# A change to a kernel

A Trainium2 kernel in raw Bass. Each change is traced through the code before it is run; then its result is given, and at the end why.

## The inputs

From the reference program:

~~~python
kernel_name = 'mk_xattn_ffn_d4_seqx_r8_1cff67'
~~~

The reference program's inputs, by name, type and shape:

~~~text
x: float32 [2, 256, 512]
ctx_4096: float32 [2, 512, 512]
mask_BxSxS2_ff0: float32 [2, 256, 512]
mask_SxS2_bk0: bool [256, 512]
L0_xattn_wq: float32 [512, 4096]
L0_xattn_wk: float32 [512, 1024]
L0_xattn_wv: float32 [512, 1024]
L0_xattn_wo: float32 [4096, 512]
L0_ffn_w12: float32 [1024, 512]
L0_ffn_b12: float32 [1024]
L0_ffn_w3: float32 [512, 512]
L0_ffn_b3: float32 [512]
L1_xattn_Wq: float32 [1536, 512]
L1_xattn_Wk: float32 [384, 512]
L1_xattn_Wv: float32 [384, 512]
L1_xattn_Wo: float32 [512, 1536]
L1_ffn_W_base: float32 [512, 512]
L1_ffn_b_base: float32 [512]
L1_ffn_W_router: float32 [8, 512]
L1_ffn_b_router: float32 [8]
L1_ffn_lora_A: float32 [8, 512, 16]
L1_ffn_lora_B: float32 [8, 16, 512]
L2_xattn_Wq: float32 [512, 4096]
L2_xattn_Wk: float32 [512, 512]
L2_xattn_Wv: float32 [512, 512]
L2_xattn_Wo: float32 [4096, 512]
L2_ffn_A: float32 [64, 16, 512]
L2_ffn_B: float32 [64, 512, 16]
L2_ffn_Wr: float32 [64, 512]
L3_xattn_w_q: float32 [512, 512]
L3_xattn_w_k: float32 [128, 512]
L3_xattn_w_v: float32 [128, 512]
L3_xattn_w_out: float32 [512, 512]
L3_ffn_W1: float32 [2048, 512]
L3_ffn_b1: float32 [2048]
L3_ffn_W2: float32 [512, 2048]
L3_ffn_b2: float32 [512]
~~~

## The kernel

This version passes the check below. Parts that the changes do not touch are left out, as marked.

~~~python
from contextlib import ExitStack
import numpy as np
import concourse.bass as bass
from concourse import mybir
ALU = mybir.AluOpType
ACT = mybir.ActivationFunctionType
AX = mybir.AxisListType
F32 = mybir.dt.float32
F32R = mybir.dt.float32r
BF16 = mybir.dt.bfloat16
U8 = mybir.dt.uint8
P = 128
B, SQ, SK, D = 2, 256, 512, 512
T = B * SQ
C = B * SK
DK = D // P
TT = T // P
HG = 4
NEG = -3.0e38
F32_MAX = 3.4028234663852886e38
MAGIC = 12582912.0
FFN_H = 2048
KB = 1024
class Layer:
    def __init__(self, name, groups, hd, self_keys, kv_every, rope):
        self.name, self.groups, self.hd, self.kv_every, self.rope = name, groups, hd, kv_every, rope
        self.self_keys = self_keys
        self.keys = SK + (SQ if self_keys else 0)
        self.kt = self.keys // P
        self.parts = 3 if self_keys else 2
        self.early = 2
        self.kv_tiles = 3 * self.parts
        self.kv_hi = 2 * self.parts
        self.pieces = [(0, 4), (4, 2)] if self_keys else [(0, 4)]
        self.scale = float(hd) ** -0.5
L0 = Layer("l0", 8, 128, False, 1, True)
L1 = Layer("l1", 4, 96, True, 1, False)
L2 = Layer("l2", 8, 128, True, 2, False)
TILES = 2 * B * HG
UNITS = B * HG
PIPE = TILES + 4
# ... lines 42 to 44 left out
def program(nc, A, out):
    ctx = ExitStack()
    with ctx:
# ... lines 48 to 50 left out
        def at(name, shape, dt, kb):
            return nc.alloc_sbuf_tensor_at(name, shape, dt, offset=base + int(kb * KB))
        def sem(name):
            return ctx.enter_context(nc.semaphore(name))
# ... lines 55 to 58 left out
        W = {"q": [at("wq_hi", [P, 4, 512], F32R, 64), at("wq_lo", [P, 4, 512], F32R, 72)],
# ... lines 60 to 63 left out
        RAW = {"q": raw_big, "o": raw_big, "kv": raw_kv}
# ... lines 65 to 70 left out
        one = at("one", [P, 1], F32, 117)
        nmax = at("nmax", [P, TILES], F32, 116.8125)
        rsum = at("rsum", [P, TILES], F32, 116.875)
        rinv = at("rinv", [P, TILES], F32, 116.9375)
        R0 = 117.5
        W["f"] = [at("wf_hi", [P, 4, 512], F32R, R0 + 74), at("wf_lo", [P, 4, 512], F32R, R0 + 82)]
# ... lines 77 to 83 left out
            def take(name, shape, dt):
                nonlocal o
                size = int(np.prod(shape[1:])) * 4
                a = at(f"{l.name}_{name}", shape, dt, o)
                o += size / KB
                return a
# ... lines 90 to 99 left out
        SP = {l.name: attention_space(l) for l in (L0, L1, L2)}
# ... lines 101 to 125 left out
        f1_w = at("f1_w", [P, TT, 8], F32, R0 + 4)
        f1_h = at("f1_h", [P, TT, P], F32, R0 + 5)
        f1_ht = [at("f1_ht_hi", [P, T], F32R, R0 + 7), at("f1_ht_lo", [P, T], F32R, R0 + 9)]
        f2_s = at("f2_s", [P, TT, 64], F32, R0)
        f2_a = at("f2_a", [P, TT, 64], F32, R0 + 1)
        f2_b = at("f2_b", [P, TT, 64], F32, R0 + 2)
        f2_g = at("f2_g", [P, TT, 64], F32, R0 + 3)
        f2_m = at("f2_m", [P, TT, 2, 8], F32, R0 + 4)
        f2_nm = at("f2_nm", [P, TT], F32, R0 + 4.25)
        f2_sum = at("f2_sum", [P, TT], F32, R0 + 4.5)
        f2_r = at("f2_r", [P, TT], F32, R0 + 4.75)
        f2_tok = at("f2_tok", [P, 2, TT, 512], F32, R0 + 5)
        f2_h = [[at(f"f2_h{c}_{n}", [P, 4, T], F32R, R0 + 21 + 16 * c + 8 * j) for j, n in enumerate(("hi", "lo"))]
                for c in range(2)]
        HT = FFN_H // P
        q_w2 = at("q_w2", [P, HT, D], BF16, 32)
        q_nat = [at(f"q_nat{i}", [P, 2048], F32, kb) for i, kb in enumerate((48, 8))]
        q_int = [at(f"q_int{i}", [P, 2048], BF16, kb) for i, kb in enumerate((56, R0 + 84))]
        q_ab = at("q_ab", [P, 4, 512], F32, 48)
        identb = at("identb", [P, P], BF16, 60)
        ones = at("ones", [P, P], F32, 60.25)
        diag4 = at("diag4", [P, 4, P], F32, 62)
        q_b1 = at("q_b1", [P, HT], F32, 61.25)
        q_am = at("q_am", [P, 32], F32, 61.3125)
        q_sw1 = at("q_sw1", [P, HT], F32, 61.4375)
        q_sw2 = at("q_sw2", [P, DK], F32, 61.5)
        q_rs = at("q_rs", [P, 2], F32, 61.53125)
        q_cm = at("q_cm", [P, HT], F32, 61.5625)
        q_mo = at("q_mo", [P, HT], F32, 61.625)
        q_mi = at("q_mi", [P, HT], F32, 61.6875)
        q_tm = at("q_tm", [P, TT], F32, 61.75)
        q_ts = at("q_ts", [P, TT], F32, 61.78125)
        h = at("h", [P, HT, T], F32, R0)
        q_w1 = at("q_w1", [P, DK, FFN_H], BF16, R0 + 32)
        xF = at("xF", [P, DK, T], F32, R0 + 48)
        xq = at("xq", [P, DK, T], BF16, R0 + 56)
        q_amx = at("q_amx", [P, T], F32, R0 + 64)
        q_xm = at("q_xm", [P, DK, T], F32, R0 + 74)
        q_srow = at("q_srow", [P, T], F32, R0 + 66)
        q_rrow = at("q_rrow", [P, T], F32, R0 + 68)
        q_t = at("q_t", [P, 2, 512], F32, R0 + 70)
        hq = at("hq", [P, HT, T], BF16, R0 + 32)
        ho = [at("ho_hi", [P, 8, T], F32R, 16), at("ho_lo", [P, 8, T], F32R, R0 + 48)]
        q_s2row = at("q_s2row", [P, D], F32, R0 + 80)
        q_b2 = at("q_b2", [P, D], F32, R0 + 82)
        ps_s = ctx.enter_context(nc.psum_tensor("ps_s", [P, 4, 512], F32))
        ps_t = [ctx.enter_context(nc.psum_tensor(f"ps_t{i}", [P, 512], F32)) for i in range(3)]
        ps_o = ctx.enter_context(nc.psum_tensor("ps_o", [P, 512], F32))
        turn_banks = [ps_t[0], ps_t[1], ps_t[2], ps_o]
        ring = [ps_s[:, i, :] for i in range(4)]
        s_const = sem("const_in")
        s_x = sem("x_in")
        s_ctx = sem("context_in")
        s_lay = sem("layer_consts_in")
        s_csplit = sem("context_split")
        s_chi = sem("context_hi")
        s_ve = sem("var_eps_ready")
        s_rstd = sem("rstd_ready")
        s_xn = sem("xn_ready")
        w_in = {r: sem(f"w_{r}_in") for r in ("q", "kv", "o", "f")}
        w_rdy = {r: sem(f"w_{r}_split") for r in ("q", "kv", "o", "f")}
        g_full = sem("gemm_tile_full")
        g_hi = sem("gemm_tile_hi_out")
        g_free = sem("gemm_tile_out")
        s_link = sem("dve_chain")
        s_plink = sem("pool_chain")
        s_ra = sem("rotated")
        s_S = sem("scores_ready")
        s_max = sem("max_ready")
        s_exp = sem("probs_ready")
        s_rec = sem("sum_inverse_ready")
        s_scl = [sem("even_probs_normalised"), sem("odd_probs_normalised")]
        s_T = sem("probs_turned")
        s_thi = sem("turned_hi_out")
        s_tlo = sem("turned_lo_out")
        s_pv = sem("attention_out_ready")
        s_ohi = sem("attention_out_hi")
        s_olo = sem("attention_out_lo")
        s_rot = sem("rotation_parts")
        s_swap = sem("halves_swapped")
        s_qk = sem("rotated_operand_ready")
        s_nat = [sem("even_rows_in"), sem("odd_rows_in")]
        s_out = sem("stored")
        class Start:
            def __init__(self, g, hi, tile, piece, unit, q, kv, o):
                self.g, self.hi, self.tile, self.piece, self.unit = g, hi, tile, piece, unit
                self.q, self.kv, self.o = q, kv, o
        counts = {n: 0 for n in ("g", "hi", "tile", "piece", "unit", "q", "kv", "o")}
        START = {}
        def phase(name, **adds):
            START[name] = Start(**counts)
            for k, v in adds.items():
                counts[k] += v
        def attention_counts(l):
            n = l.groups
            kv = n // l.kv_every
            parts = B * (2 if l.self_keys else 1)
            phase(l.name, g=8 * n + 2 * kv * parts, hi=4 * n + kv * parts, tile=n * TILES,
                  piece=n * TILES * len(l.pieces) + kv * parts, unit=n * UNITS, q=n, kv=kv, o=n)
        phase("ln0", g=4, hi=4)
        attention_counts(L0)
        phase("ln1", g=4, hi=4)
        phase("f0", g=8 + 4, hi=0, q=1, o=1)
        phase("ln2", g=4, hi=4)
        attention_counts(L1)
        phase("ln3", g=4, hi=4)
        phase("f1", g=4 + 4 + 1 + 4, hi=1, q=1, kv=1, o=1)
        phase("ln4", g=4, hi=4)
        attention_counts(L2)
        phase("ln5", g=4, hi=4)
        phase("f2", g=1 + 8 + 8 + 4, hi=8, q=2, kv=1, o=1)
        phase("ln6", g=4, hi=4)
        phase("l3", g=2 * (2 + 2 + 2 + 4 + 4), hi=2 * (2 + 2 + 4), q=2, kv=2, o=2)
        phase("ln7", g=4, hi=4)
        phase("f3", q=4, o=4)
        def passes(pe, o, a, b, start, stop):
            pe.matmul(o, a[0], b[0], start=start, stop=False)
            pe.matmul(o, a[0], b[1], start=False, stop=False)
            return pe.matmul(o, a[1], b[0], start=False, stop=stop)
        def planes(t, *index):
            return [p[index] for p in t]
        def load(sp, role, n, src, before, parts=P, cols=512, tiles=4):
            if before is not None:
                sp.wait_ge(w_rdy[before[0]], before[1] * 8)
            sp.dma_start(RAW[role][0:parts, 0:tiles, 0:cols], src).then_inc(w_in[role], 16)
        def split(pool, role, n, used, piece, parts=P, cols=512):
            if piece == 0:
                pool.wait_ge(w_in[role], n * 16 + 16)
                if used is not None:
                    pool.wait_ge(g_full, used)
            w = RAW[role][0:parts, piece, 0:cols]
            hi = W[role][0][0:parts, piece, 0:cols]
            lo = W[role][1][0:parts, piece, 0:cols]
            pool.tensor_tensor(hi, w, one[0:parts, 0:1].to_broadcast([parts, cols]), ALU.mult).then_inc(w_rdy[role], 1)
            pool.wait_ge(w_rdy[role], n * 8 + (2 * piece + 1))
            pool.tensor_tensor(lo, w, hi.bitcast(F32), ALU.subtract).then_inc(w_rdy[role], 1)
        def split_all(pool, role, n, used, parts=P, cols=512):
            for piece in range(4):
                split(pool, role, n, used, piece, parts, cols)
        class Norm:
            def __init__(self, i):
                self.i, self.c = i, START[f"ln{i}"]
            def dve(self, e, link):
                if self.c.g:
                    e.wait_ge(g_free, self.c.g)
                for t in range(TT - 1 if self.c.g else 0, TT):
                    last = e.bn_stats(st[:, t, :], x[:, t, :])
                link(last)
                for t in range(TT):
                    last = e.bn_aggr(mv[:, t, :], st[:, t, :])
                link(last)
                e.tensor_scalar(veps[:, :], mv[:, :, 1], 1e-5, None, ALU.add).then_inc(s_ve, 1)
                e.wait_ge(s_rstd, self.i + 1)
                if self.i:
                    e.wait_ge(g_full, self.c.g)
                for t in range(TT):
                    e.tensor_scalar(xn[:, t, :], x[:, t, :], mv[:, t, 0:1], rstd[:, t:t + 1],
                                    ALU.subtract, ALU.mult).then_inc(s_xn, 1)
                turn_dve(e, self.c.g, self.c.hi, xT, turn_banks)
            def pool(self, e):
                e.wait_ge(s_ve, self.i + 1)
                e.tensor_tensor(rstd[:, :], veps[:, :], mhalf[:, :], ALU.pow).then_inc(s_rstd, 1)
            def pe(self, e):
                e.wait_ge(s_xn, TT * (self.i + 1))
                turn_pe(e, xn, self.c.g, turn_banks)
            def act(self, e):
                turn_act(e, self.c.g, self.c.hi, xT, turn_banks)
        def banks_at(g):
            return [ring[(g + d) % 4] for d in range(4)]
        def turn_pe(e, src, g, banks):
            for d in range(4):
                if g + d > 3:
                    e.wait_ge(g_free, g + d - 3)
                for t in range(TT):
                    mm = e.transpose(banks[d][:, t * P:(t + 1) * P], src[:, t, d * P:(d + 1) * P], ident[:, :])
                mm.then_inc(g_full, 1)
        def hi_act(e, dst, src, g, scale=1.0):
            e.wait_ge(g_full, g + 1)
            e.activation(dst, src, ACT.Copy, scale=scale).then_inc(g_hi, 1)
        def lo_dve(e, dst, hi, src, hin, scale=1.0):
            e.wait_ge(g_hi, hin + 1)
            if scale == 1.0:
                e.tensor_tensor(dst, src, hi.bitcast(F32), ALU.subtract).then_inc(g_free, 1)
                return
            e.scalar_tensor_tensor(out=dst, in0=src, scalar=scale, in1=hi.bitcast(F32),
                                   op0=ALU.mult, op1=ALU.subtract).then_inc(g_free, 1)
        def turn_act(e, g, hi, dst, banks):
            for d in range(4):
                hi_act(e, dst[0][:, d, :], banks[d][:, :], g + d)
        def turn_dve(e, g, hi, dst, banks):
            for d in range(4):
                lo_dve(e, dst[1][:, d, :], dst[0][:, d, :], banks[d][:, :], hi + d)
        class Job:
            def __init__(self, n, kind, g, i, own, end):
                self.n, self.kind, self.g, self.i, self.own, self.end = n, kind, g, i, own, end
                self.width = SQ if own else 512
                self.hi = self.rope = self.stage = None
        ORDER = {
            "l0": ["k1 o0 o1 v1 o2 o3 q0 k0 q1 v0 q2 q3"],
            "l1": ["k1 K1 o0 v1 V1 o1 o2 o3 q0 k0 K0 q1 v0 V0 q2 q3"],
            "l2": ["k1 K1 o0 v1 V1 o1 o2 o3 q0 q1 q2 q3", "o0 o1 o2 o3 q0 q1 k0 K0 q2 v0 V0 q3"],
        }
        FIRST = {"l0": "k0 v0 q0 q1 q2 q3", "l1": "q0 k0 K0 q1 v0 V0 q2 q3", "l2": "q0 k0 K0 q1 v0 V0 q2 q3"}
        class Attention:
            def __init__(self, l, A, first_before, free=None):
                self.free = free
                self.l, self.s, self.c = l, SP[l.name], START[l.name]
                self.wkv, self.wq, self.wo = A[l.name + "_wkv"], A[l.name + "_wq"], A[l.name + "_wo"]
                self.first_before = first_before
                self.kvs = l.groups // l.kv_every
                self.N = l.groups * TILES
                self.place()
            def place(self):
                l = self.l
                self.jobs, self.parts, self.ended, self.values = [], {}, {}, {}
                def job(name, g, slots):
                    kind, i = name[0].lower(), int(name[1])
                    j = Job(len(self.jobs), kind, g, i, name[0].isupper(), slots[-1])
                    self.jobs.append(j)
                    for part, k in enumerate(slots):
                        self.parts.setdefault(k, []).append((j, part))
                    self.ended.setdefault(j.end, []).append(j)
                    if kind == "v":
                        self.values.setdefault((j.end + 2) | 1, []).append(j)
                first = FIRST[l.name].split()
                self.begin = -len(first)
                for n, name in enumerate(first):
                    job(name, 0, [self.begin + n] * 4)
                for g in range(l.groups):
                    order = ORDER[l.name][g % l.kv_every].split()
                    per = len(order) * 4 // TILES
                    kv = g // l.kv_every
                    for n, name in enumerate(order):
                        own = {"q": g + 1, "o": g - 1}.get(name[0], kv + (name[1] == "0"))
                        last = l.groups if name[0] in "qo" else self.kvs
                        if 0 <= own < last:
                            job(name, own, [g * TILES + (4 * n + part) // per for part in range(4)])
                n = self.N
                job("o0", l.groups - 1, [n - 2, n - 2, n - 1, n - 1])
                job("o1", l.groups - 1, [n, n, n + 1, n + 1])
                job("o2", l.groups - 1, [n + 2, n + 2, n + 2, n + 4])
                job("o3", l.groups - 1, [n + 2, n + 2, n + 2, n + 4])
                self.slots = range(self.begin, n + 7)
                his = [j for j in self.jobs if j.kind in "qk"]
                for i, j in enumerate(his):
                    j.hi = i
                    j.rope = i if l.rope else None
                for i, j in enumerate(x for x in self.jobs if x.kind == "v"):
                    j.stage = i
                self.find = {(j.kind, j.g, j.i, j.own): j for j in self.jobs}
                self.piece, self.v_piece, p = {}, {}, 0
                for k in self.slots:
                    for j in self.values.get(k, ()):
                        self.v_piece[j.n] = p
                        p += 1
                    if 0 <= k - 2 < n:
                        for m in range(len(l.pieces)):
                            self.piece[k - 2, m] = p
                            p += 1
                assert len(self.jobs) == 8 * l.groups + 2 * self.kvs * B * (2 if l.self_keys else 1)
            def full(self, j):
                return self.c.g + j.n + 1
            def bank(self, j):
                return (ring[3], ps_t[2][:, :])[j.n % 2]
            def unit_at(self, k):
                return (k - 5) // 2 if k % 2 and 0 <= k - 5 < self.N else None
            def turned(self, tile):
                return self.c.piece + self.piece[tile, len(self.l.pieces) - 1] + 1
            def scores_out(self, k):
                return ring[k % 2] if self.l.rope else \
                    ps_s[:, :, :].rearrange("p a n -> p (a n)")[:, 768 * (k % 2):768 * (k % 2) + 768]
            def key_at(self, k, kk):
                if k % 2 == 0 or not self.l.self_keys:
                    return kk * P
                return kk * P + SQ if kk < 4 else (kk - 4) * P
            def q_planes(self, g):
                return self.s.q[g % 2]
            def o_planes(self, u, hd):
                hh, b = u % HG, u // HG % B
                return [a[0:hd, hh, b * SQ:(b + 1) * SQ] for a in self.s.q[u // UNITS % 2]]
            def qk_tile(self, j, plane):
                hd, sp = self.l.hd, self.s
                if j.kind == "q":
                    return sp.q[j.g % 2][plane][0:hd, j.i, :]
                return sp.k[plane][0:hd, j.i, SK:SK + SQ] if j.own else sp.k[plane][0:hd, j.i, 0:SK]
            def v_tile(self, j, plane):
                lo, hi = (4, 6) if j.own else (0, 4)
                return self.s.v[plane][:, j.i, lo:hi, 0:self.l.hd]
            def v_turned(self, j):
                return ps_t[self.v_piece[j.n] % 2][:, 0:j.width].rearrange("p (t d) -> p t d", d=P)[:, :, 0:self.l.hd]
            def raw_before(self, g):
                return ("q", self.c.q + 1) if g == 0 else ("o", self.c.o + g)
            def sp_first(self, e):
                l, c = self.l, self.c
                load(e, "q", c.q, self.wq[0], self.first_before, cols=HG * l.hd)
                load(e, "kv", c.kv, self.wkv[0], ("kv", c.kv) if c.kv else None, cols=2 * l.hd)
            def sp(self, e):
                l, c = self.l, self.c
                for g in range(l.groups):
                    before = self.raw_before(g)
                    if g + 1 < l.groups:
                        load(e, "q", None, self.wq[g + 1], before, cols=HG * l.hd)
                        before = ("q", c.q + g + 2)
                    kv = g // l.kv_every
                    if g % l.kv_every == 0 and kv + 1 < self.kvs:
                        load(e, "kv", None, self.wkv[kv + 1], ("kv", c.kv + kv + 1), cols=2 * l.hd)
                    load(e, "o", None, self.wo[g], before, parts=l.hd)
            def pool_first(self, e):
                l, c = self.l, self.c
                split_all(e, "kv", c.kv, self.free["kv"], cols=2 * l.hd)
                for piece in range(2):
                    split(e, "q", c.q, self.free["q"], piece, cols=HG * l.hd)
            def pool_second(self, e):
                for piece in range(2, 4):
                    split(e, "q", self.c.q, None, piece, cols=HG * self.l.hd)
            def pool(self, e):
                l, c, sp = self.l, self.c, self.s
                def next_q(g, piece):
                    if g + 1 < l.groups:
                        split(e, "q", c.q + g + 1, self.full(self.find["q", g, 3, False]), piece, cols=HG * l.hd)
                def next_kv(g, piece):
                    kv = g // l.kv_every
                    if g % l.kv_every == 0 and kv + 1 < self.kvs:
                        split(e, "kv", c.kv + kv + 1, self.full(self.find["v", kv, 1, l.self_keys]), piece, cols=2 * l.hd)
                def own_o(g, piece):
                    used = self.full(self.find["o", g - 1, 3, False]) if g else c.g
                    split(e, "o", c.o + g, used, piece, parts=l.hd)
                if not l.rope:
                    for g in range(l.groups):
                        for piece in range(4):
                            next_q(g, piece)
                        for piece in range(4):
                            next_kv(g, piece)
                        for piece in range(4):
                            own_o(g, piece)
                    return
                for k in self.slots:
                    for j in self.ended.get(k - 1, ()):
                        if j.rope is not None:
                            r = j.rope
                            e.wait_ge(g_free, self.full(j))
                            e.wait_ge(s_rot, r + 1)
                            e.tensor_tensor(sp.ra[:, r % 2, :], sp.ra[:, r % 2, :], sp.rb[:, r % 2, :], ALU.add)\
                                .then_inc(s_ra, 1)
                    g, s = k // TILES, k % TILES
                    if not 0 <= k < self.N:
                        continue
                    if 2 <= s < 6:
                        next_q(g, s - 2)
                    if s in (6, 7):
                        next_kv(g, 2 * (s - 6))
                        next_kv(g, 2 * (s - 6) + 1)
                    if s == 8:
                        own_o(g, 0)
                    if s == 12:
                        own_o(g, 1)
                        own_o(g, 2)
                    if s == 13:
                        own_o(g, 3)
            def pe(self, e):
                l, c, sp = self.l, self.c, self.s
                hd = l.hd
                def operand_ready(j):
                    if j.rope is not None:
                        e.wait_ge(s_qk, j.rope + 1)
                    else:
                        e.wait_ge(g_free, self.full(j))
                def project(j, part):
                    o = self.bank(j)
                    if j.n == 0:
                        e.wait_ge(g_free, c.g - 3 + part)
                    elif part == 0:
                        e.wait_ge(g_free, c.g + max(0, j.n - 1))
                    if j.kind == "o":
                        t, u0 = j.i, c.unit + j.g * UNITS
                        if part == 0 and t == 0:
                            e.wait_ge(w_rdy["o"], 8 * (c.o + j.g + 1))
                        if part == 0 and t < 2:
                            e.wait_ge(s_olo, u0 + HG)
                        if t >= 2:
                            e.wait_ge(s_olo, u0 + HG + part + 1)
                        mm = passes(e, o, planes(self.q_planes(j.g), slice(0, hd), part, slice(t * P, (t + 1) * P)),
                                    planes(W["o"], slice(0, hd), part, slice(None)), part == 0, part == HG - 1)
                    elif j.kind == "q":
                        if part == 0 and j.i == 0:
                            e.wait_ge(w_rdy["q"], 8 * (c.q + j.g + 1))
                        mm = passes(e, o[0:hd, :], planes(W["q"], slice(None), part, slice(j.i * hd, (j.i + 1) * hd)),
                                    planes(xT, slice(None), part, slice(0, T)), part == 0, part == DK - 1)
                    else:
                        if part == 0:
                            e.wait_ge(w_rdy["kv"], 8 * (c.kv + j.g + 1))
                            e.wait_ge(s_csplit, DK)
                        c0 = hd if j.kind == "v" else 0
                        src, lo = (xT, j.i * SQ) if j.own else (cT, j.i * SK)
                        mm = passes(e, o[0:hd, 0:j.width], planes(W["kv"], slice(None), part, slice(c0, c0 + hd)),
                                    planes(src, slice(None), part, slice(lo, lo + j.width)), part == 0, part == DK - 1)
                    if part == 3:
                        mm.then_inc(g_full, 1)
                def scores(k):
                    g, i = k // TILES, k % TILES
                    u, qt = i // 2, i % 2
                    b, hh = u // HG, u % HG
                    if b == 0 and qt == 0:
                        operand_ready(self.find["q", g, hh, False])
                    if i % 8 == 0 and g % l.kv_every == 0:
                        operand_ready(self.find["k", g // l.kv_every, b, False])
                        if l.self_keys:
                            operand_ready(self.find["k", g // l.kv_every, b, True])
                    q = planes(self.q_planes(g), slice(0, hd), hh, slice(b * SQ + qt * P, b * SQ + (qt + 1) * P))
                    o = self.scores_out(k)
                    if k >= 2:
                        e.wait_ge(s_max if l.rope else s_exp, c.tile + k - 1)
                    at = self.key_at(k, 0)
                    mm = passes(e, o[:, at:at + SK], q, planes(sp.k, slice(0, hd), b, slice(0, SK)), True, True)
                    if l.self_keys:
                        if k >= 1:
                            e.wait_ge(s_exp, c.tile + k)
                        at = self.key_at(k, 4)
                        mm = passes(e, o[:, at:at + SQ], q, planes(sp.k, slice(0, hd), b, slice(SK, SK + SQ)), True, True)
                    mm.then_inc(s_S, 1)
                def take_turn_bank(p):
                    if p >= 2:
                        e.wait_ge(s_tlo, c.piece + p - 1)
                    return ps_t[p % 2]
                def turn(k):
                    e.wait_ge(s_scl[k % 2], (c.tile + k) // 2 + 1)
                    for m, (k0, nk) in enumerate(l.pieces):
                        o = take_turn_bank(self.piece[k, m])
                        for kk in range(nk):
                            at = self.key_at(k, k0 + kk)
                            mm = e.transpose(o[:, kk * P:(kk + 1) * P], sp.p[:, k % 3, at:at + P], ident[:, :])
                        mm.then_inc(s_T, 1)
                def turn_values(j):
                    o = take_turn_bank(self.v_piece[j.n])
                    e.wait_ge(g_free, self.full(j))
                    for t in range(j.width // P):
                        mm = e.transpose(o[:, t * P:t * P + hd], xn[0:hd, j.stage % 4, t * P:(t + 1) * P], ident[0:hd, 0:hd])
                    mm.then_inc(s_T, 1)
                def attend(u):
                    b = u // HG % B
                    if u % UNITS % HG == 0 and u // UNITS % l.kv_every == 0:
                        for own in range(2 if l.self_keys else 1):
                            j = self.find["v", u // UNITS // l.kv_every, b, own == 1]
                            e.wait_ge(s_tlo, c.piece + self.v_piece[j.n] + 1)
                    e.wait_ge(s_tlo, self.turned(2 * u + 1))
# ... lines 571 to 576 left out
                for k in self.slots:
# ... lines 578 to 581 left out
                    for j in self.values.get(k, ()):
                        turn_values(j)
                    for j, part in self.parts.get(k, ()):
                        project(j, part)
                    if 0 <= k - 2 < self.N:
                        turn(k - 2)
            def act(self, e):
                l, c, sp = self.l, self.c, self.s
                hd = l.hd
                def turned_hi(k):
                    u, qt = k // 2, k % 2
                    if qt == 0 and u >= 2:
                        e.wait_ge(s_pv, c.unit + u - 1)
                    for m, (k0, nk) in enumerate(l.pieces):
                        p = self.piece[k, m]
                        e.wait_ge(s_T, c.piece + p + 1)
                        e.activation(sp.pt[u % 2][0][:, k0:k0 + nk, qt * P:(qt + 1) * P],
                                     ps_t[p % 2][:, 0:nk * P].rearrange("p (k q) -> p k q", q=P), ACT.Copy).then_inc(s_thi, 1)
                for k in self.slots:
# ... lines 601 to 610 left out
                    if 0 <= k - 1 < self.N and k % 2:
                        e.wait_ge(s_rec, c.tile + k)
                        pr = sp.p[:, (k - 1) % 3, :]
                        e.activation(pr, pr, ACT.Copy, scale=rinv[:, (k - 1) % TILES:(k - 1) % TILES + 1]).then_inc(s_scl[0], 1)
                    for j in self.ended.get(k - 1, ()):
                        if j.rope is None and j.kind in "qk":
# ... lines 617 to 619 left out
                    if 0 <= k < self.N:
                        i = k % TILES
                        e.wait_ge(s_max, c.tile + k + 1)
                        e.activation(sp.p[:, k % 3, :], sp.p[:, k % 3, :] if l.rope else self.scores_out(k), ACT.Exp,
# ... lines 624 to 637 left out
            def dve(self, e, link):
                l, c, sp = self.l, self.c, self.s
                hd = l.hd
                def largest(k):
                    g, i = k // TILES, k % TILES
                    b, qt = i // (2 * HG), i % 2
                    e.wait_ge(s_S, c.tile + k + 1)
                    if l.rope:
                        if k >= 3:
                            e.wait_ge(s_T, self.turned(k - 3))
                        e.tensor_tensor_reduce(out=sp.p[:, k % 3, :], in0=self.scores_out(k), in1=sp.mask[:, 2 * b + qt, :],
                                               scale=-1.0, scalar=F32_MAX, op0=ALU.add, op1=ALU.min,
                                               accum_out=nmax[:, i:i + 1]).then_inc(s_max, 1)
                    else:
                        e.tensor_reduce(nmax[:, i:i + 1], self.scores_out(k), AX.X, ALU.max, negate=True).then_inc(s_max, 1)
                def turned_lo(k):
                    u, qt = k // 2, k % 2
                    for m, (k0, nk) in enumerate(l.pieces):
                        p = self.piece[k, m]
                        pt = [a[:, k0:k0 + nk, qt * P:(qt + 1) * P] for a in sp.pt[u % 2]]
                        e.wait_ge(s_thi, c.piece + p + 1)
                        e.tensor_tensor(pt[1], ps_t[p % 2][:, 0:nk * P].rearrange("p (k q) -> p k q", q=P),
                                        pt[0].bitcast(F32), ALU.subtract).then_inc(s_tlo, 1)
                def operand_lo(j, src, done):
                    dst, hi = self.qk_tile(j, 1), self.qk_tile(j, 0)
                    e.wait_ge(g_hi, c.hi + j.hi + 1)
                    if j.kind == "k":
                        e.tensor_tensor(dst, src, hi.bitcast(F32), ALU.subtract).then_inc(done, 1)
                    else:
                        e.scalar_tensor_tensor(out=dst, in0=src, scalar=l.scale, in1=hi.bitcast(F32),
                                               op0=ALU.mult, op1=ALU.subtract).then_inc(done, 1)
                def rotate(j):
                    b2 = B if j.kind == "q" else 1
                    def v3(a):
                        return a.rearrange("p (b t) -> p b t", b=b2)
                    def tab(t):
                        a = t[:, 0:512 // b2]
                        return a.rearrange("p (b t) -> p b t", b=1) if b2 == 1 else a.unsqueeze(1).to_broadcast([P, b2, SQ])
# ... lines 676 to 696 left out
                for k in self.slots:
                    if 0 <= k - 1 < self.N:
                        i = (k - 1) % TILES
                        e.wait_ge(s_exp, c.tile + k)
                        e.reciprocal(rinv[:, i:i + 1], rsum[:, i:i + 1]).then_inc(s_rec, 1)
# ... lines 702 to 731 left out
        def ring_of(n, c):
            return ring[(c.g + n) % 4]
        def turned(e, c, d, n=0):
            if n == 0:
                e.wait_ge(g_free, c.g - 3 + d)
        def take_bank(e, n, c):
            if c.g + n > 3:
                e.wait_ge(g_free, c.g + n - 3)
            return ring_of(n, c)
        def token_gemm(e, n, c, a, b, kts, width=512):
            for t in range(TT):
                o = take_bank(e, n + t, c)
                for k in kts:
                    if c is c1:
                        turned(e, c, k, n + t)
                    mm = passes(e, o[:, 0:width], a(k, t), b(k), k == kts[0], k == kts[-1])
                mm.then_inc(g_full, 1)
        def add_to_x(e, n, c, last=False):
            for t in range(TT):
                e.wait_ge(g_full, c.g + n + t + 1)
                e.tensor_tensor(x[:, t, :], ring_of(n + t, c), x[:, t, :], ALU.add).then_inc(g_free, 1)
                if last and t < TT - 1:
                    e.wait_ge(g_free, c.g + n + t + 1)
                    e.bn_stats(st[:, t, :], x[:, t, :])
        def add_row(e, row, link):
            for t in range(TT):
                last = e.tensor_tensor(x[:, t, :], x[:, t, :], row, ALU.add)
            link(last)
        def xT_of(d, t):
            return planes(xT, slice(None), d, slice(t * P, (t + 1) * P))
        c0 = START["f0"]
        s_f0e, s_f0s, s_f0hi, s_f0lo = (sem(f"f0_{n}") for n in ("exp", "bias_negated", "hi", "lo"))
        def f0_sp(e):
            load(e, "q", c0.q, A["f0_w12"][0], ("o", c0.o))
            e.wait_ge(g_full, c0.g - 4)
            e.dma_start(f0_b12[:, :], A["f0_b12"]).then_inc(s_lay, 16)
            e.dma_start(f_rowb[:, :], A["f0_b3"]).then_inc(s_lay, 16)
            load(e, "o", c0.o, A["f0_w12"][1], ("q", c0.q + 1))
            e.wait_ge(g_full, c0.g)
            load(e, "f", 0, A["f0_w3"], None)
        def f0_pool_first(e):
            split_all(e, "q", c0.q, c0.g - 8)
        def f0_pool(e):
            split_all(e, "o", c0.o, c0.g - 4)
            split_all(e, "f", 0, c0.g - 4)
# ... lines 777 to 791 left out
        def f0_act(e):
            for j in range(4):
                e.wait_ge(g_full, c0.g + 2 * j + 1)
                e.wait_ge(s_f0s, 1)
                if j >= 2:
                    e.wait_ge(g_free, c0.g + 2 * j - 3)
                e.activation(f0_e[:, j % 2, :], ring_of(2 * j, c0), ACT.Exp, bias=f0_nb[:, j:j + 1],
                             scale=-1.0).then_inc(s_f0e, 1)
                e.wait_ge(g_free, c0.g + 2 * j + 2)
                e.activation(f_h[0][:, j, :], f0_g[:, :], ACT.Copy).then_inc(s_f0hi, 1)
# ... lines 802 to 820 left out
        def f1_sp(e):
            load(e, "kv", c1.kv, A["f1_wa"], ("kv", c1.kv), cols=256)
            load(e, "q", c1.q, A["f1_wb"], ("o", c1.o))
            e.wait_ge(g_full, c1.g - 4)
            e.dma_start(f_rowb[:, :], A["f1_bb"]).then_inc(s_lay, 16)
            e.dma_start(f1_br[:, :], A["f1_br"]).then_inc(s_lay, 16)
            load(e, "o", c1.o, A["f1_lb"], ("q", c1.q + 1), cols=128)
        def f1_pool_first(e):
            split_all(e, "kv", c1.kv, c1.g - 8, cols=256)
            split_all(e, "q", c1.q, c1.g - 8)
        def f1_pool(e):
            split_all(e, "o", c1.o, c1.g - 4, cols=128)
# ... lines 833 to 850 left out
        def f1_act(e):
            hi_act(e, f1_ht[0][:, :], ring_of(8, c1), c1.g + 8)
# ... lines 853 to 881 left out
        def f2_sp(e):
            load(e, "kv", c2.kv, A["f2_wr"], ("kv", c2.kv), cols=64)
            load(e, "q", c2.q, A["f2_wa"][0], ("o", c2.o))
            load(e, "o", c2.o, A["f2_wa"][1], ("q", c2.q + 1))
            load(e, "q", c2.q + 1, A["f2_wb"][1], ("o", c2.o + 1))
            e.wait_ge(g_full, c2.g)
            load(e, "f", 1, A["f2_wb"][0], ("f", 1))
        def f2_pool_first(e):
            split_all(e, "kv", c2.kv, c2.g - 8, cols=64)
            split_all(e, "q", c2.q, c2.g - 8)
        def f2_pool(e):
            split_all(e, "o", c2.o, c2.g - 4)
            split_all(e, "f", 1, c2.g - 4)
            split_all(e, "q", c2.q + 1, c2.g + 5)
# ... lines 896 to 918 left out
        def f2_act(e):
            for t in range(TT):
                e.wait_ge(s_f2m, 1)
                e.activation(f2_g[:, t, :], f2_s[:, t, :], ACT.Exp, bias=f2_nm[:, t:t + 1]).then_inc(s_f2e, 1)
            for half in range(2):
                turn_act(e, c2.g + 9 + 4 * half, c2.hi + 4 * half, f2_h[half], banks_at(c2.g + 9 + 4 * half))
# ... lines 925 to 958 left out
        s3 = {n: sem(f"l3_{n}") for n in ("S", "max", "exp", "rec", "scl", "T", "thi", "tlo", "pv", "ohi", "olo", "zero")}
        L3_G = 14
        def l3_sp(e):
            load(e, "kv", c3.kv, A["l3_wkv"][0], ("kv", c3.kv), cols=192)
            load(e, "q", c3.q, A["l3_wq"][0], ("q", c3.q))
            e.wait_ge(g_full, c3.g - 4)
            e.dma_start(l3m8[:, :, :], A["l3_mask"]).then_inc(s_lay, 16)
            e.dma_start(l3sel[:, :], A["l3_sel"]).then_inc(s_lay, 16)
            load(e, "kv", c3.kv + 1, A["l3_wkv"][1], ("kv", c3.kv + 1), cols=192)
            load(e, "o", c3.o, A["l3_wo"][0], ("q", c3.q + 1))
            load(e, "q", c3.q + 1, A["l3_wq"][1], ("o", c3.o + 1))
            load(e, "o", c3.o + 1, A["l3_wo"][1], ("q", c3.q + 2))
        def l3_pool_first(e):
            for g in range(4):
                if g == 2:
                    split_all(e, "kv", c3.kv, c2.g + 1, cols=192)
                    e.wait_ge(g_full, c3.g - 4)
                for y in range(2):
                    e.memset(l3y[g][y][:, :].bitcast(F32), 0.0).then_inc(s3["zero"], 1)
        def l3_pool(e):
# ... lines 979 to 981 left out
            for G in range(2):
                if G == 1:
                    split_all(e, "o", c3.o + 1, c3.g + L3_G)
                for i in range(L3_TILES):
                    e.wait_ge(s3["rec"], G * L3_TILES + i + 1)
                    e.tensor_tensor(l3p[:, i % 4, :], l3p[:, i % 4, :], rinv[:, i % TILES:i % TILES + 1].to_broadcast([P, SK]),
                                    ALU.mult).then_inc(s3["scl"], 1)
                    if i % 16 == 8:
                        split(e, "q", c3.q + 1 + G, c3.g + L3_G * G + 10, i // 16)
        def l3_tile(i):
            return i // 16, i // 4 % 4, i // 2 % 2, i % 2
        def l3_out(u):
            return ring[1][:, 0:SQ] if u % 2 else ps_o[:, 0:SQ]
        def l3_pe(e):
            for G in range(2):
# ... lines 997 to 1022 left out
                e.wait_ge(g_free, c3.g + n)
                k0, u0 = G * L3_TILES, G * L3_UNITS
                for i in range(L3_PIPE):
                    if i < L3_TILES:
                        m, g, b, qt = l3_tile(i)
                        if i >= 2:
                            e.wait_ge(s3["max"], k0 + i - 1)
                        for y in range(2):
                            mm = e.matmul(ring[i % 2 * 2], l3x[:, m, b * SQ + qt * P:b * SQ + (qt + 1) * P],
                                          l3y[g][y][:, b * SK:(b + 1) * SK], start=y == 0, stop=y == 1)
                        mm.then_inc(s3["S"], 1)
                    if i >= 6 and i % 2 == 0:
                        u = (i - 6) // 2
                        b = u % B
                        e.wait_ge(s3["tlo"], k0 + 2 * u + 2)
                        if u >= 2:
                            e.wait_ge(s3["olo"], u0 + u - 1)
# ... lines 1040 to 1045 left out
                    if 0 <= j < L3_TILES:
                        e.wait_ge(s3["scl"], k0 + j + 1)
                        if k0 + j >= 3:
                            e.wait_ge(s3["tlo"], k0 + j - 2)
                        for k in range(4):
                            mm = e.transpose(ps_t[j % 3][:, k * P:(k + 1) * P], l3p[:, j % 4, k * P:(k + 1) * P], ident[:, :])
# ... lines 1052 to 1056 left out
        def l3_ot(u, y):
            m, g, b, _ = l3_tile(2 * u)
            return l3ot[y][32 * g:32 * g + 32, m, b * SQ:(b + 1) * SQ]
        def l3_act(e):
            e.wait_ge(s3["zero"], 8)
            for G in range(2):
# ... lines 1063 to 1074 left out
                for m in range(4):
                    if m >= 2:
                        e.wait_ge(g_free, n + m - 1)
                    hi_act(e, l3t[:, m % 2, :], ring[(n + m) % 4], n + m, 0.25)
                k0, u0 = G * L3_TILES, G * L3_UNITS
                for i in range(L3_PIPE + 1):
                    if i >= 7 and i % 2 == 1:
# ... lines 1082 to 1086 left out
                    if 0 <= j < L3_TILES:
                        u = j // 2
                        e.wait_ge(s3["T"], k0 + j + 1)
                        if u >= 2:
                            e.wait_ge(s3["pv"], u0 + u - 1)
                        e.activation(l3pt[u % 2][0][:, :, j % 2 * P:(j % 2 + 1) * P],
                                     ps_t[j % 3][:, :].rearrange("p (k q) -> p k q", q=P), ACT.Copy).then_inc(s3["thi"], 1)
                    if i < L3_TILES:
                        c = i % TILES
                        e.wait_ge(s3["max"], k0 + i + 1)
                        e.activation(l3p[:, i % 4, :], l3p[:, i % 4, :], ACT.Exp, bias=nmax[:, c:c + 1], scale=-1.0,
                                     accum_out=rsum[:, c:c + 1]).then_inc(s3["exp"], 1)
        def l3_dve(e, link):
# ... lines 1100 to 1102 left out
            for G in range(2):
# ... lines 1104 to 1127 left out
                n += 4
                k0, u0 = G * L3_TILES, G * L3_UNITS
                for i in range(L3_PIPE + 1):
                    if i < L3_TILES:
                        m, g, b, qt = l3_tile(i)
                        c = i % TILES
                        e.wait_ge(s3["S"], k0 + i + 1)
                        if k0 + i >= 4:
                            e.wait_ge(s3["T"], k0 + i - 3)
                        e.tensor_tensor_reduce(out=l3p[:, i % 4, :], in0=ring[i % 2 * 2], in1=l3mask[:, qt, :],
                                               scale=-1.0, scalar=F32_MAX, op0=ALU.add, op1=ALU.min,
                                               accum_out=nmax[:, c:c + 1]).then_inc(s3["max"], 1)
                    j = i - 1
                    if 0 <= j < L3_TILES:
                        c = j % TILES
                        e.wait_ge(s3["exp"], k0 + j + 1)
                        if k0 + j >= TILES:
                            e.wait_ge(s3["scl"], k0 + j + 1 - TILES)
                        e.reciprocal(rinv[:, c:c + 1], rsum[:, c:c + 1]).then_inc(s3["rec"], 1)
                    if i >= 7 and i % 2 == 1:
# ... lines 1148 to 1153 left out
                    if 0 <= j < L3_TILES:
                        pt = [a[:, :, j % 2 * P:(j % 2 + 1) * P] for a in l3pt[j // 2 % 2]]
                        e.wait_ge(s3["thi"], k0 + j + 1)
                        e.tensor_tensor(pt[1], ps_t[j % 3][:, :].rearrange("p (k q) -> p k q", q=P), pt[0].bitcast(F32),
                                        ALU.subtract).then_inc(s3["tlo"], 1)
# ... lines 1159 to 1165 left out
            def rows_in(cc):
                if cc >= 2:
                    e.wait_ge(s4["rows_int"], cc - 1)
                e.dma_start(q_nat[cc % 2][:, :], A["f3_w1n"][cc] if cc < 4 else A["f3_w2n"][cc - 4]).then_inc(s_nat[cc % 2], 16)
            def load_chunk(cc):
                role = "qo"[cc % 2]
                src = A["f3_w1"][cc] if cc < 4 else A["f3_w2"][cc - 4]
                before = ("o", cf.o + cc // 2) if role == "q" else ("q", cf.q + cc // 2 + 1)
                load(e, role, (cf.q if role == "q" else cf.o) + cc // 2, src, before)
# ... lines 1175 to 1196 left out
        def f3_pool(e):
            for cc in range(1, 8):
                if 2 <= cc < 6:
                    e.wait_ge(s4["out_full"], 4 * (cc - 1))
                if cc >= 6:
                    e.wait_ge(s4["used"], 4 * (cc - 5))
                split_all(e, "qo"[cc % 2], (cf.q, cf.o)[cc % 2] + cc // 2, cf.g - 4)
        def f3_pe(e):
            e.wait_ge(g_free, cf.g)
            e.wait_ge(s4["x_outliers"], 1)
            def turn_rows(cc):
                e.wait_ge(s4["rows_int"], cc + 1)
                for part in range(2):
                    n = 2 * cc + part
                    if n >= 2:
                        e.wait_ge(s4["turned_out"], n - 1)
                    for k in range(8):
                        if cc < 4:
                            a = (k % 4) * 512 + (2 * part + k // 4) * P
                        else:
                            a = (8 * part + k) * P
                        mm = e.transpose(ps_t[n % 2][:, :].bitcast(BF16)[:, k * P:(k + 1) * P],
                                         q_int[cc % 2][:, a:a + P], identb[:, :])
                    mm.then_inc(s4["turned"], 1)
            def turn_largest(which):
                if which == 0:
                    e.wait_ge(s4["largest"], 1)
                else:
                    e.wait_ge(s4["magnitude_used"], HT)
                for t in range(TT):
                    mm = e.transpose(scale_bank[0][:, t * P:(t + 1) * P], q_amx[:, t * P:(t + 1) * P], ident[:, :])
                mm.then_inc(s4["row_full"], 1)
            def spread(which):
                e.wait_ge(s4["diag"], which + 1)
                if which == 2:
                    e.wait_ge(s4["row_out"], 3)
                for t in range(TT):
                    mm = e.matmul(scale_bank[1][:, t * P:(t + 1) * P], ones[:, :], diag4[:, t, :], start=True, stop=True)
                mm.then_inc(s4["row_full"], 1)
# ... lines 1236 to 1284 left out
        def f3_act(e):
# ... lines 1286 to 1289 left out
            for step in range(9):
# ... lines 1291 to 1299 left out
                if cc < 0:
                    continue
                for part in range(2):
                    n = 2 * cc + part
                    e.wait_ge(s4["turned"], n + 1)
                    src = ps_t[n % 2][:, :].bitcast(BF16).rearrange("p (k w) -> p k w", k=2 if cc < 4 else 8)
                    dst = q_w1[:, 2 * part:2 * part + 2, cc * 512:(cc + 1) * 512] if cc < 4 else \
                        q_w2[:, 8 * part:8 * part + 8, (cc - 4) * P:(cc - 3) * P]
                    e.activation(dst, src, ACT.Copy).then_inc(s4["turned_out"], 1)
            e.wait_ge(s4["masks"], 1)
            def outlier_hi(hb):
                if hb >= 8:
                    e.wait_ge(s4["used"], hb - 7)
                e.activation(ho[0][:, hb % 8, :], h[:, hb, :], ACT.Copy, scale=q_mo[:, hb:hb + 1]).then_inc(s4["hi"], 1)
# ... lines 1314 to 1324 left out
            def masks(n):
                e.tensor_scalar(q_mo[:, 0:n], q_cm[:, 0:n], 3.0, None, ALU.is_gt)
                return e.tensor_scalar(q_mi[:, 0:n], q_cm[:, 0:n], 3.0, None, ALU.is_le)
# ... lines 1328 to 1344 left out
            def make_diag(scales):
                for t in range(4):
                    last = e.tensor_scalar(diag4[:, t, :], ident[:, :], scales[:, t:t + 1], None, ALU.mult)
                last.then_inc(s4["diag"], 1)
            def token_scales(before):
                e.wait_ge(s4["row_full"], before + 1)
                e.tensor_reduce(q_tm[:, :], scale_bank[0].rearrange("p (t n) -> p t n", t=TT), AX.X, ALU.max)\
                    .then_inc(s4["row_out"], 1)
                e.wait_ge(s4["row_out"], before + 1)
                link(e.tensor_scalar(q_ts[:, :], q_tm[:, :], 1.0 / 127.0, 1e-8, ALU.mult, ALU.max))
                make_diag(q_ts)
            def scale_rows(before):
                e.wait_ge(s4["row_full"], before + 1)
                e.tensor_copy(q_srow[:, :], scale_bank[1]).then_inc(s4["row_out"], 1)
                e.wait_ge(s4["row_out"], before + 1)
                link(e.reciprocal(q_rrow[:, :], q_srow[:, :]))
            def quantise(dst, src, keep, i, done):
                t = q_t[:, i % 2, :]
                link(e.scalar_tensor_tensor(out=t, in0=src, scalar=keep, in1=q_rrow[:, :], op0=ALU.mult, op1=ALU.mult))
                link(e.tensor_scalar(t, t, MAGIC, MAGIC + 127.0, ALU.add, ALU.min))
                e.tensor_scalar(dst, t, MAGIC - 127.0, -MAGIC, ALU.max, ALU.add).then_inc(done, 1)
# ... lines 1366 to 1403 left out
            def outlier_lo(hb):
                e.wait_ge(s4["hi"], hb + 1)
                e.scalar_tensor_tensor(out=ho[1][:, hb % 8, :], in0=h[:, hb, :], scalar=q_mo[:, hb:hb + 1],
                                       in1=ho[0][:, hb % 8, :].bitcast(F32), op0=ALU.mult, op1=ALU.subtract)\
                    .then_inc(s4["lo"], 1)
# ... lines 1409 to 1440 left out
        a1 = Attention(L1, A, ("o", START["l1"].o), {"q": START["f0"].g + 8, "kv": START["f0"].g})
        a2 = Attention(L2, A, ("o", START["l2"].o), {"q": START["f1"].g + 8, "kv": START["f1"].g + 4})
        LAY = {"l0": 16 * 3, "f0": 16 * 5, "f1": 16 * 7, "l3": 16 * 9, "f3": 16 * 11}
        block = ctx.enter_context(nc.Block())
# ... lines 1445 to 1541 left out
            def link(ins):
                links[0] += 1
                ins.then_inc(s_link, 1)
                e.wait_ge(s_link, links[0])
# ... lines 1546 to 1565 left out
    def k_tiles(w):
        return w.reshape(-1, 128, w.shape[1]).transpose(1, 0, 2)
    def groups(w, n):
        return np.stack([k_tiles(w[:, j * (w.shape[1] // n):(j + 1) * (w.shape[1] // n)]) for j in range(n)])
    def head_rows(w, n, hd):
        return w.reshape(n, 4, hd, 512).transpose(0, 2, 1, 3)
    def rows(b):
        return np.broadcast_to(b, (128, b.shape[0]))
# ... lines 1574 to 1621 left out
def kernel(**inputs):
# ... lines 1623 to 1629 left out
    A = {k[3:]: nc.dram_tensor(k, v.shape, _mybir.dt.from_np(v.dtype), kind="ExternalInput").ap() for k, v in arrays.items()}
    out = nc.dram_tensor("out", (2, 256, 512), _mybir.dt.float32, kind="ExternalOutput").ap()
# ... lines 1632 to 1635 left out
~~~

## The check

Each version is built for the chip and then run in the instruction-level simulator with its race detector on. The run must end, and the outputs must be finite and agree with the reference within bounds. A version can fail by a data race, a semaphore race, a deadlock, NaN or inf, wrong values, a read of memory that it has not written, or a refusal by the build. The simulator fills memory that was never written with NaN and refuses most reads of bytes that still belong to an earlier tile.

## Change 1, to the kernel above

~~~diff
--- before.py
+++ after.py
@@ -323,7 +323,7 @@
         ORDER = {
             "l0": ["k1 o0 o1 v1 o2 o3 q0 k0 q1 v0 q2 q3"],
             "l1": ["k1 K1 o0 v1 V1 o1 o2 o3 q0 k0 K0 q1 v0 V0 q2 q3"],
-            "l2": ["k1 K1 o0 v1 V1 o1 o2 o3 q0 q1 q2 q3", "o0 o1 o2 o3 q0 q1 k0 K0 q2 v0 V0 q3"],
+            "l2": ["k1 K1 o0 v1 V1 o1 o2 o3 q0 q1 q2 q3", "o0 o1 q0 o2 o3 q1 k0 K0 q2 v0 V0 q3"],
         }
         FIRST = {"l0": "k0 v0 q0 q1 q2 q3", "l1": "q0 k0 K0 q1 v0 V0 q2 q3", "l2": "q0 k0 K0 q1 v0 V0 q2 q3"}
         class Attention:
@@ -353,13 +353,15 @@
                     job(name, 0, [self.begin + n] * 4)
                 for g in range(l.groups):
                     order = ORDER[l.name][g % l.kv_every].split()
-                    per = len(order) * 4 // TILES
+                    even = 4 if len(order) == 12 else 5
+                    pair = len(order) * 8 // TILES
                     kv = g // l.kv_every
                     for n, name in enumerate(order):
                         own = {"q": g + 1, "o": g - 1}.get(name[0], kv + (name[1] == "0"))
                         last = l.groups if name[0] in "qo" else self.kvs
                         if 0 <= own < last:
-                            job(name, own, [g * TILES + (4 * n + part) // per for part in range(4)])
+                            job(name, own, [g * TILES + (4 * n + part) // pair * 2 + ((4 * n + part) % pair >= even)
+                                             for part in range(4)])
                 n = self.N
                 job("o0", l.groups - 1, [n - 2, n - 2, n - 1, n - 1])
                 job("o1", l.groups - 1, [n, n, n + 1, n + 1])
~~~

### Trace

1. The hunks.
   - `ORDER["l2"][1]` changes from `o0 o1 o2 o3 q0 ...` to `o0 o1 q0 o2 o3 ...`. It touches `sp.q`, the two projection banks and the job numbers behind `g_full` and `g_free`.
   - `per` becomes `even` and `pair`, which alters the slots of job parts in L0, L1 and L2, and through `j.end` the `ended` table in L0 and L2.

2. Slot arithmetic. TILES = 16. With 12 jobs, `pair` = 96 // 16 = 6 and `even` = 4, so even slots take 4 parts and odd slots 2. Job ends move from 1,2,3,5,6,7,... to 0,2,3,4,6,7,8,10,11,12,14,15. With 16 jobs, `pair` = 8 and `even` = 5. The last part is 47 -> slot 15 or 63 -> slot 15, so no job leaves its group. Part order stays monotone.

3. Does an early `o` job wait for an output not yet issued? `unit_at(k)` puts unit 7 of group g-1 at slot 2*7+5-16 = 3. `o2` part 3 waits `s_olo, u0 + HG + 4`. In L0 `o2` is n=4, parts 16..19, slots 5,5,6,6. In L1 it is n=6, starting at slot 6. In l2[1] it is now n=3, parts 12..15, all slot 4. Each follows slot 3, so no cycle arises here. The tail `job("o2", ... n + 4)` is unchanged.

4. Does `k1` ending at slot 0 overwrite keys still in use? The previous group's tile 15 scores are issued in slot -1, ahead of `k1` on PE. The Trainium skill's TensorE page states that matmuls complete in program order, and the key write waits for that job's `g_full`. Closed by PE order.

5. Values. L0 `v1` is n=3, end 4, staged at (4+2)|1 = 7. L1 `v1` and `V1` end at 3 and 4, staged at 5 and 7. L1 `v0` and `V0` end at 12 and 13, both staged at 15. The b=1 values are first needed at unit 4, slot 13, and the last old reader is issued in slot 3. These slots hold.

6. Now the reordered list. Take L2, g=1. `own = {"q": g + 1, "o": g - 1}`, so `q0` belongs to group 2 and `o2`, `o3` to group 0. `q_planes(g)` returns `self.s.q[g % 2]`, so both use `s.q[0]`. `o_planes` likewise places group 0's attention outputs in `self.s.q[u // UNITS % 2]` = `s.q[0]`.

7. Which bytes? `qk_tile` for `q0` is `sp.q[j.g % 2][plane][0:hd, j.i, :]`, that is head 0, all 512 columns. `o2` part 0 reads `planes(self.q_planes(j.g), slice(0, hd), part, slice(t * P, (t + 1) * P))`: head 0, columns 256..383. `o3` part 0 reads head 0, columns 384..511. The destination of `q0` covers both.

8. When are they accessed? `q0` is n=2, parts 8..11, slots 2,2,3,3, and increments `g_full` in slot 3. ACT handles `self.ended.get(k - 1)` in slot 4 for `j.rope is None and j.kind in "qk"`. DVE's `operand_lo` writes plane 1 after `g_hi`. PE issues `o2` in slot 4 and `o3` in slots 5,5,6,6.

9. Does a wait hold ACT until `o2` has read? The `q0` output needs its own `g_full`, which precedes `o2` on PE. The exact ACT lines 617 to 619 are left out. A wait there for `o2`'s own `g_full` would be a different scheme from the per-job count `self.full(j)`, and no printed line shows one. In the old order `q0` came after `o3`, so with in-order PE completion its own `g_full` covered the reads of these bytes.

10. Does a wait hold `o2` behind the write? Part 0 waits `g_free, c.g + max(0, j.n - 1)`. `q0` has number j.n-1, so its own release is count c.g + j.n and is not required. The `s_olo` waits concern unit outputs only. ACT/DVE writes and the PE read of head 0, columns 256..383 are therefore unordered.

11. What of `o3`? Its number is two above `q0`'s, so its `g_free` wait does include `q0`'s release. It reads group 2's queries in place of group 0's outputs at head 0. That is wrong data on every schedule, for g = 1, 3, 5; g = 7 has no next `q`.

12. Weights and banks: `bank(j)` still alternates by `j.n`, with its `g_free` wait. The `pool` weight splits find their counts through `self.find`, so they follow the new numbering.

13. Weighing: the slot rebalancing holds where printed, but moving `q0` ahead of `o2` and `o3` breaks the reuse of `s.q`. The unordered pair at `o2` is met before `o3` consumes overwritten data, so with the race detector on, a data race in SBUF is the expected first report. Wrong values would follow otherwise.

Verdict before the run: it fails with a data race (chance of passing: 3 in 100).

### Result

The version failed with a data race.

~~~text
RaceCondition: Single-core race (core 0)
WRITE(l2_q0_hi_108) without proper synchronization with prior op READ(l2_q0_hi_108) which is PE instruction #5996, but this WRITE is only synchronized with PE instructions through #5988.
Prior Instruction I-9730 :  PE Matmult out=[dt.float32@ps_t2_set:[[512, 128], [1, 512]]] in=[dt.float32r@wo_lo_58_set:[[2048, 128], [1, 512]], dt.float32r@l2_q0_hi_108_set+256:[[2048, 128], [1, 128]]] start_tensor_calc=False stop_tensor_calc=False tile_size=(128, 128) tile_position=(0, 0) 
Current Instruction I-19242 : ACT Activation wait:S[gemm_tile_full]>=224 out=[dt.float32r@l2_q0_hi_108_set:[[2048, 128], [1, 512]]] in=[dt.float32@ps_s_set+1536:[[2048, 128], [1, 512]], 0, 0.08838834764831845, 0] func=ActivationFunctionType.Copy  update:S[gemm_tile_hi_out]++1
~~~

## Trying a fix

Steps 6 to 10 found it. The ACT write is `q0` of group 2, job 18 of L2: `g_full` target 205 + 18 + 1 = 224, source `ring[3]`. PE #5996, reading `l2_q0_hi_108` at +256, is part 0 of `o2`, job 19. Only `ORDER["l2"][1]` needs its order back.

~~~diff
--- before.py
+++ after.py
@@ -324,5 +324,5 @@
             "l0": ["k1 o0 o1 v1 o2 o3 q0 k0 q1 v0 q2 q3"],
             "l1": ["k1 K1 o0 v1 V1 o1 o2 o3 q0 k0 K0 q1 v0 V0 q2 q3"],
-            "l2": ["k1 K1 o0 v1 V1 o1 o2 o3 q0 q1 q2 q3", "o0 o1 q0 o2 o3 q1 k0 K0 q2 v0 V0 q3"],
+            "l2": ["k1 K1 o0 v1 V1 o1 o2 o3 q0 q1 q2 q3", "o0 o1 o2 o3 q0 q1 k0 K0 q2 v0 V0 q3"],
         }
         FIRST = {"l0": "k0 v0 q0 q1 q2 q3", "l1": "q0 k0 K0 q1 v0 V0 q2 q3", "l2": "q0 k0 K0 q1 v0 V0 q2 q3"}
~~~

Every reader of the old outputs again precedes `q0` on PE, so its `g_full` target covers them. The even/odd split stays. The risk is a deadlock in L2: `o2` becomes n=2 with slots 2,2,3,3. Its part 3 needs unit 7, attended in slot 3, as in the passing kernel; part 1 moves from slot 3 to 2 but needs only unit 5. The run had already reached L2, so L0 and L1 had raised nothing. Chance of passing: 92 in 100.

The patched version passed the check.

The pass confirms that putting `o2` and `o3` back before `q0` cures the race, and that the deadlock named as a risk does not occur in the simulator; the patched version was not run on a chip. The cure adds no new wait. It gives up the change's reorder of `ORDER["l2"][1]` and keeps the even/odd slots, which now pass without it. In the printed orders of L0, L1 and L2, no other `q` precedes an `o`.

## Why change 1 failed

The deciding rule comes from the code: a projection's count covers only the PE reads issued before it. Before the change, `q0` followed `o2` and `o3`, so in-order matmul completion made its count prove them finished, with no wait of their own.

A chip would be harmed. The engines run independently, and `o3`, which waits for `q0`'s release, would read group 2's queries in head 0 (not run).

The trace in hindsight. The trace's verdict of a data race was right, and steps 6 to 10 decided it. The try's forecast of a pass held too.

Step 9 rested on left-out ACT lines; the wait in the message now settles that ACT waits for `q0`'s own count. The patched version keeps the new slot arithmetic and passes, which bears out steps 2 to 5 in the simulator, except step 3's slots for `o2` in the reordered list, which the patch takes away. The second fault, `o3` reading overwritten data in step 11, was not reached by any run. The patched version lacks it, because `o3` again precedes `q0`.

To carry over. When jobs on one engine are reordered, list which alternating buffer each job reads and where its result is later written. Then check that what the writer waits for, one count or a chain of waits, still comes after every old reader of those bytes.
